# A change to a kernel

A Trainium2 kernel in Tile for eight cores. Each change is traced through the code before it is run; then its result is given, and at the end why.

## The inputs

From the reference program:

~~~python
kernel_name = 'mk_adj_preln_d2_adj_r2_cf1188'
~~~

The reference program's inputs, by name, type and shape, before any split over the cores:

~~~text
x: bfloat16 [2048, 512]
adj: bfloat16 [2048, 2048]
L1_gnn_W: bfloat16 [8, 512, 64]
L1_gnn_a1: bfloat16 [8, 64]
L1_gnn_a2: bfloat16 [8, 64]
L1_gnn_W1: bfloat16 [256, 512]
L1_gnn_b1: bfloat16 [256]
L1_gnn_W2: bfloat16 [128, 256]
L1_gnn_b2: bfloat16 [128]
L1_gnn_W3: bfloat16 [256, 128]
L1_gnn_b3: bfloat16 [256]
L1_gnn_W4: bfloat16 [512, 256]
L1_gnn_b4: bfloat16 [512]
~~~

## The kernel

This version passes the check below.

~~~python
import contextlib
from concourse.libnrt import PhysicalAddress, get_dma_mask_from_physical, logical_to_physical_core_id
from concourse import mybir
import concourse.bass as bass
BF = mybir.dt.bfloat16
F32 = mybir.dt.float32
ALU = mybir.AluOpType
AF = mybir.ActivationFunctionType
AX = mybir.AxisListType
GROUPS = [list(range(8))]
K1 = 8
K2 = 12
P1 = 7
BIG = 1e30
LIMIT = 60.0
NWARM = 18
def input_shard_spec():
    return {}
def kernel(tc, ins, outs):
    nc = tc.nc
    V, A, P, T = nc.vector, nc.scalar, nc.gpsimd, nc.tensor
    x, adj = ins["x"], ins["adj"]
    out = outs[0]
    A.preload_act_table_set("natural_log_exp_and_others")
    def gather(dst, src, i):
        inc = cc.remote_dma_broadcast_einops(dst, src, remote_sem=cc.sems[i], repeat="R p f -> S p R f")
        cc.wait_inc(cc.sems[i], inc, acquire=[dst])
    with contextlib.ExitStack() as es:
        sb = es.enter_context(tc.sbuf_pool(name="sb", bufs=1))
        pt = es.enter_context(tc.psum_pool(name="pt", bufs=2))
        pm = es.enter_context(tc.psum_pool(name="pm", bufs=3))
        pa = es.enter_context(tc.psum_pool(name="pa", bufs=2))
        po = es.enter_context(tc.psum_pool(name="po", bufs=1))
        ident = sb.tile([128, 128], BF, name="ident")
        onesf = sb.tile([128, 128], BF, name="onesf")
        P.memset(onesf[:], 1.0)
        P.affine_select(ident[:], onesf[:], pattern=[[-1, 128]], compare_op=ALU.is_equal, fill=0.0,
                        base=0, channel_multiplier=1)
        stat = sb.tile([128, 8, 4], F32, name="stat")
        zf0 = sb.tile([128, 4096], BF, name="zf0")
        zf1 = sb.tile([128, 4096], BF, name="zf1")
        zf0c = [zf0[:, c * 2048:(c + 1) * 2048].rearrange("p (r f) -> p r f", r=8) for c in range(2)]
        dall = sb.tile([128, 8, 32], F32, name="dall")
        wst = [sb.tile([128, 8, 3, 2, 66], BF, name=f"wst{j}") for j in range(4)]
        cl = sb.tile([128, 8, 128], BF, name="cl")
        P.memset(cl[:], 0.0)
        P.memset(cl[32:33], 1.0)
        fin = [zf0[:].rearrange("p (r f) -> p r f", r=8), zf1[:].rearrange("p (r f) -> p r f", r=8)]
        cc = es.enter_context(tc.collective(replica_groups=GROUPS, sems=12,
                                            shared_outs=[stat[:], zf0[:], zf1[:], dall[:], cl[:], *(w[:] for w in wst)]))
        ET = mybir.EngineType
        es.enter_context(tc.manual_schedule(engines={ET.PE, ET.Activation, ET.DVE, ET.Pool}))
        zeros = sb.tile([128, 512], BF, name="zeros")
        V.memset(zeros[:], 0.0)
        epst = sb.tile([128, 1], F32, name="epst")
        V.memset(epst[:], 1e-5)
        rr = sb.tile([128, 8, 256], BF, name="rr")
        P.memset(rr[:], 0.0)
        P.tensor_scalar(rr[0:8], ident[0:8, 0:8].unsqueeze(2).to_broadcast([8, 8, 256]), -1.0, None, op0=ALU.mult)
        l0_cm = tc.sbuf_pool(name="l0", bufs=1)
        l0 = l0_cm.__enter__()
        row0 = nc.sync.partition_id() * 256
        arow = l0.tile([128, 2, 2048], BF, name="arow")
        acol = l0.tile([128, 16, 256], BF, name="acol")
        xo = sb.tile([128, 2, 512], BF, name="xo")
        xf = l0.tile([128, 16, 512], BF, name="xf")
        nc.sync.dma_start(out=xo[:], in_=x[bass.ds(row0, 256), :].rearrange("(t p) f -> p t f", p=128))
        for q in range(4):
            nc.sync.dma_start(out=arow[:, :, q * 512:(q + 1) * 512],
                              in_=adj[bass.ds(row0, 256), q * 512:(q + 1) * 512].rearrange("(t p) m -> p t m", p=128))
        for q in range(4):
            nc.sync.dma_start(out=acol[:, q * 4:(q + 1) * 4, :],
                              in_=adj[q * 512:(q + 1) * 512, bass.ds(row0, 256)].rearrange("(k p) n -> p k n", p=128))
        def load_x(lo, hi):
            nc.sync.dma_start(out=xf[:, lo:hi, :], in_=x[lo * 128:hi * 128, :].rearrange("(k p) f -> p k f", p=128))
        load_x(0, 4)
        load_x(4, 7)
        o1p = po.tile([128, 2, 256], F32, name="o1p", tag="o1p")
        def warm(n):
            for _ in range(n):
                T.matmul(o1p[:].rearrange("p a n -> p (a n)"), lhsT=zeros[:, 0:128], rhs=zeros[:], start=True, stop=False, skip_group_check=True)
        warm(8)
        st = sb.tile([128, 2, 6], F32, name="st")
        mv = sb.tile([128, 2, 2], F32, name="mv")
        for t in range(2):
            V.bn_stats(st[:, t, :], xo[:, t, :])
            V.bn_aggr(mv[:, t, :], st[:, t, :])
        vare = sb.tile([128, 2], F32, name="vare")
        nmean = sb.tile([128, 2], F32, name="nmean")
        V.tensor_scalar(vare[:], mv[:, :, 1], 1e-5, None, op0=ALU.add)
        sqv = sb.tile([128, 2], F32, name="sqv")
        V.tensor_scalar(nmean[:], mv[:, :, 0], -1.0, None, op0=ALU.mult)
        rsum = sb.tile([128, 2, 5], F32, name="rsum")
        V.memset(rsum[:, :, 4:5], 1.0)
        junk = l0.tile([128, 2, 512], BF, name="junk")
        at = sb.tile([128, 16, 256], BF, name="at")
        sp = l0.tile([128, 16, 256], BF, name="sp")
        rs = sb.tile([128, 2], F32, name="rs")
        tps = []
        degp = pm.tile([128, 2], F32, name="degp", tag="mm")
        T.matmul(degp[:], lhsT=zeros[:, 0:128], rhs=zeros[:, 0:2], start=True, stop=False, skip_group_check=True)
        def sum_cols(q):
            for k in range(q * 4, q * 4 + 4):
                for t in range(2):
                    T.matmul(degp[:, t:t + 1], lhsT=acol[:, k, t * 128:(t + 1) * 128], rhs=onesf[:, 0:1], start=False,
                             stop=k == 15, skip_group_check=True)
        def sum_rows(q):
            A.activation(junk[:, 0, :], arow[:, 0, q * 512:(q + 1) * 512], AF.Copy, scale=0.5, accum_out=rsum[:, 0, q:q + 1])
            V.tensor_scalar(junk[:, 1, :], arow[:, 1, q * 512:(q + 1) * 512], 0.5, 0.0, op0=ALU.mult, op1=ALU.add,
                            accum_out=rsum[:, 1, q:q + 1])
        def turn(q):
            tps.append(pt.tile([128, 4, 256], BF, name="tp", tag="tp"))
            for kk in range(4):
                for t in range(2):
                    k = q * 4 + kk
                    T.transpose(tps[q][:, kk, t * 128:(t + 1) * 128], arow[:, t, k * 128:(k + 1) * 128], ident[:])
        def keep(eng, q):
            (eng.copy if eng is A else eng.tensor_copy)(at[:, q * 4:(q + 1) * 4, :], tps[q][:])
        def add_s(q):
            V.tensor_tensor(sp[:, q * 4:(q + 1) * 4, :], at[:, q * 4:(q + 1) * 4, :], acol[:, q * 4:(q + 1) * 4, :], op=ALU.add)
        sum_rows(0)
        turn(0)
        keep(A, 0)
        sum_rows(1)
        turn(1)
        keep(V, 1)
        sum_rows(2)
        sum_rows(3)
        turn(2)
        sum_cols(0)
        sum_cols(1)
        turn(3)
        sum_cols(2)
        sum_cols(3)
        keep(A, 2)
        V.tensor_reduce(rs[:], rsum[:], axis=AX.X, op=ALU.add)
        A.activation(sqv[:], vare[:], AF.Ln)
        A.activation(sqv[:], sqv[:], AF.Exp, scale=0.5)
        keep(V, 3)
        add_s(0)
        warm(NWARM)
        deg = sb.tile([128, 2], F32, name="deg")
        qq_ = sb.tile([128, 2], F32, name="qq_")
        pay = sb.tile([128, 2, 2], F32, name="pay")
        dinv = sb.tile([128, 2], F32, name="dinv")
        dhal = sb.tile([128, 2], F32, name="dhal")
        V.scalar_tensor_tensor(deg[:], degp[:], 0.5, rs[:], op0=ALU.mult, op1=ALU.add)
        V.scalar_tensor_tensor(qq_[:], deg[:], 1e-30, vare[:], op0=ALU.max, op1=ALU.mult)
        add_s(1)
        A.activation(qq_[:], qq_[:], AF.Ln)
        A.activation(qq_[:], qq_[:], AF.Exp, scale=-0.5)
        V.scalar_tensor_tensor(pay[:, :, 0], deg[:], 0.0, qq_[:], op0=ALU.is_gt, op1=ALU.mult)
        V.tensor_mul(pay[:, :, 1], nmean[:], pay[:, :, 0])
        gather(stat[:], pay[:].rearrange("p t c -> p (t c)"), 0)
        for k in (7, 10, 13):
            V.tensor_copy(xf[:, k, 0:1], pay[:, 0, 0:1])
        add_s(2)
        load_x(7, 10)
        load_x(10, 13)
        load_x(13, 16)
        wsb = sb.tile([128, 4, 8, 64], BF, name="wsb")
        ab = sb.tile([128, 2, 512], BF, name="ab")
        w1 = sb.tile([128, 2, 512], BF, name="w1")
        w2 = sb.tile([128, 256], BF, name="w2")
        w3 = sb.tile([128, 2, 128], BF, name="w3")
        w4 = sb.tile([128, 4, 256], BF, name="w4")
        bb = sb.tile([128, 8], BF, name="bb")
        b4 = sb.tile([128, 512], BF, name="b4")
        for tl in (wsb[:, 0, 0, 0:1], wsb[:, 1, 0, 0:1], wsb[:, 2, 0, 0:1], wsb[:, 3, 0, 0:1], ab[:, 0, 0:1], ab[:, 1, 0:1],
                   w2[:, 0:1], w3[:, 0, 0:1]):
            P.tensor_copy(tl, pay[:, 0, 0:1])
        for kt in range(4):
            nc.sync.dma_start(out=wsb[:, kt], in_=ins["L1_gnn_W"][:, kt * 128:(kt + 1) * 128, :].rearrange("h p d -> p h d"))
        nc.sync.dma_start(out=ab[:, 0, :], in_=ins["L1_gnn_a1"][:, :].flatten().partition_broadcast(128))
        nc.sync.dma_start(out=ab[:, 1, :], in_=ins["L1_gnn_a2"][:, :].flatten().partition_broadcast(128))
        nc.sync.dma_start(out=w2[:], in_=ins["L1_gnn_W2"][:, :])
        nc.sync.dma_start(out=w3[:], in_=ins["L1_gnn_W3"][:, :].rearrange("(t p) f -> p t f", p=128))
        g = l0.tile([128, 16, 512], BF, name="g")
        for k in range(16):
            sc, bi = stat[:, k // 2, (k % 2) * 2:(k % 2) * 2 + 1], stat[:, k // 2, (k % 2) * 2 + 1:(k % 2) * 2 + 2]
            if k in (1, 3, 6, 8, 10, 12, 14):
                A.activation(g[:, k, :], xf[:, k, :], AF.Relu, bias=bi, scale=sc)
                continue
            eng = P if k == 15 else V
            eng.tensor_scalar(g[:, k, :], xf[:, k, :], sc, bi, op0=ALU.mult, op1=ALU.add)
            if k in (0, 2, 15):
                eng.tensor_scalar(g[:, k, :], g[:, k, :], 0.0, None, op0=ALU.max)
            elif k in (5, 9, 13):
                two = g[:, 4:6, :] if k == 5 else g[:, k - 2:k + 1:2, :]
                V.tensor_scalar(two, two, 0.0, None, op0=ALU.max)
            if k == 2:
                add_s(3)
        go = l0.tile([128, 2, 512], BF, name="go")
        V.tensor_mul(dinv[:], sqv[:], pay[:, :, 0])
        V.tensor_scalar(dhal[:], dinv[:], 0.5, None, op0=ALU.mult)
        for t in range(2):
            V.tensor_scalar(go[:, t, :], xo[:, t, :], pay[:, t, 0:1], pay[:, t, 1:2], op0=ALU.mult, op1=ALU.add)
            V.tensor_scalar(go[:, t, :], go[:, t, :], 0.0, dinv[:, t:t + 1], op0=ALU.max, op1=ALU.mult)
        wa = sb.tile([128, 4, 2, 8], BF, name="wa")
        wt = l0.tile([128, 4, 2, 8, 64], BF, name="wt")
        waf = sb.tile([128, 4, 2, 8], F32, name="waf")
        wrep = sb.tile([128, 4, 8, 128], BF, name="wrep")
        def mul_wa(eng, i, c):
            eng.tensor_tensor(wt[:, c, i], wsb[:, c], ab[:, i, :].rearrange("p (h d) -> p h d", h=8), op=ALU.mult)
        def sum_wa(i, c):
            V.tensor_reduce(waf[:, c, i, :], wt[:, c, i], axis=AX.X, op=ALU.add)
        mask = sb.tile([128, 16, 256], BF, name="mask")
        mbias = sb.tile([128, 16 - K2, 256], BF, name="mbias")
        atg = at[:].rearrange("p (r t) n -> p t r n", t=2)
        V.tensor_scalar(mask[:].rearrange("p (t r) n -> p t r n", t=2), atg, 0.0, None, op0=ALU.is_gt)
        V.tensor_scalar(mbias[:], atg[:, 1, K2 - 8:8], 0.0, -BIG, op0=ALU.is_le, op1=ALU.mult)
        zo = [l0.tile([128, 512], BF, name=f"zo{t}") for t in range(2)]
        zps = [pm.tile([128, 512], F32, name="zp", tag="mm") for t in range(2)]
        for t, k in [(t, k) for k in range(8) for t in range(2)] + [(t, k) for t in range(2) for k in range(8, 16)]:
            T.matmul(zps[t][:], lhsT=sp[:, k, t * 128:(t + 1) * 128], rhs=g[:, k, :], start=k == 0, stop=k == 15)
        for t in range(2):
            V.scalar_tensor_tensor(zo[t][:], zps[t][:], dhal[:, t:t + 1], go[:, t, :], op0=ALU.mult, op1=ALU.add)
            if t == 0:
                for c in range(2):
                    gather(zf0c[c], zo[0][:, c * 256:c * 256 + 256], 1 if c == 0 else 10)
            else:
                gather(fin[1], zo[1][:], 2)
                for tl in (w1[:, 0, 0:1], w4[:, 0, 0:1], bb[:, 0:1], bb[:, 2:3], bb[:, 3:4], b4[:, 0:1]):
                    P.tensor_copy(tl, zo[1][:, 0:1])
                nc.sync.dma_start(out=w1[:], in_=ins["L1_gnn_W1"][:, :].rearrange("(t p) f -> p t f", p=128))
                nc.sync.dma_start(out=b4[:], in_=ins["L1_gnn_b4"][:].partition_broadcast(128))
                nc.sync.dma_start(out=w4[:], in_=ins["L1_gnn_W4"][:, :].rearrange("(t p) f -> p t f", p=128))
                nc.sync.dma_start(out=bb[:, 0:2], in_=ins["L1_gnn_b1"][:].rearrange("(t p) -> p t", p=128))
                nc.sync.dma_start(out=bb[:, 2:3], in_=ins["L1_gnn_b2"][:].rearrange("(t p) -> p t", p=128))
                nc.sync.dma_start(out=bb[:, 3:5], in_=ins["L1_gnn_b3"][:].rearrange("(t p) -> p t", p=128))
            for c in (2 * t, 2 * t + 1):
                mul_wa(V, 0, c)
                sum_wa(0, c)
                if t == 0:
                    mul_wa(P, 1, c)
        V.tensor_copy(wa[:, :, 0], waf[:, :, 0])
        P.tensor_copy(wrep[:], wa[:, :, 0, :].unsqueeze(3).to_broadcast([128, 4, 8, 128]))
        for c in range(4):
            if c >= 2:
                mul_wa(V, 1, c)
            sum_wa(1, c)
        V.tensor_copy(wa[:, :, 1], waf[:, :, 1])
        bf32 = sb.tile([128, 5], F32, name="bf32")
        w1t = sb.tile([128, 4, 256], BF, name="w1t")
        w2t = sb.tile([128, 2, 128], BF, name="w2t")
        w3t = sb.tile([128, 256], BF, name="w3t")
        w4t = sb.tile([128, 2, 512], BF, name="w4t")
        tp = pt.tile([128, 4, 128], BF, name="tp2", tag="tp")
        for c in range(2):
            T.transpose(tp[:, c, :], w2[:, c * 128:(c + 1) * 128], ident[:])
            T.transpose(tp[:, 2 + c, :], w3[:, c, :], ident[:])
        A.copy(w2t[:], tp[:, 0:2, :])
        A.copy(w3t[:], tp[:, 2:4, :].rearrange("p a b -> p (a b)"))
        st2 = sb.tile([128, 2, 6], F32, name="st2")
        mv2 = sb.tile([128, 2, 2], F32, name="mv2")
        rs2 = sb.tile([128, 2], F32, name="rs2")
        nb2 = sb.tile([128, 2], F32, name="nb2")
        h2 = sb.tile([128, 2, 512], BF, name="h2")
        h2t = sb.tile([128, 4, 256], BF, name="h2t")
        yps = [pm.tile([128, 512], F32, name="yp", tag="mm") for t in range(2)]
        for t in range(2):
            T.matmul(yps[t][:], lhsT=ident[:], rhs=xo[:, t, :], start=True, stop=False, skip_group_check=True)
        for c in range(2):
            for t in range(2):
                for r in range(8):
                    T.matmul(yps[t][:, c * 256:c * 256 + 256], lhsT=at[:, r * 2, t * 128:(t + 1) * 128], rhs=zf0c[c][:, r, :],
                             start=False, stop=False, skip_group_check=True)
        for t in range(2):
            for r in range(8):
                T.matmul(yps[t][:], lhsT=at[:, r * 2 + 1, t * 128:(t + 1) * 128], rhs=fin[1][:, r, :],
                         start=False, stop=r == 7, skip_group_check=True)
        l0_cm.__exit__(None, None, None)
        at_cm = tc.sbuf_pool(name="att", bufs=1)
        ap_ = at_cm.__enter__()
        wk_cm = tc.sbuf_pool(name="wk", bufs=2)
        wk = wk_cm.__enter__()
        dpt = pm.tile([128, 160], F32, name="dp", tag="mm")
        dp = dpt[:, 0:32].rearrange("p (t h) -> p t h", t=2)
        dtp = dpt[0:8, 32:160]
        rps, wps = {}, {}
        def make_d(t):
            for c in range(4):
                T.matmul(dp[:, t, :], lhsT=h2t[:, c, t * 128:(t + 1) * 128], rhs=wa[:, c].rearrange("p a h -> p (a h)"), start=c == 0, stop=c == 3)
        def make_r(j, ts=(0, 1)):
            if 0 in ts:
                rps[j] = pa.tile([128, 2, 256], F32, name="rp", tag="acc")
            n = slice(ts[0] * 128, ts[-1] * 128 + 128)
            for b in range(2):
                for c in range(4):
                    T.matmul(rps[j][:, b, n], lhsT=wrep[:, c, 2 * j + b, :], rhs=h2t[:, c, n], start=c == 0, stop=c == 3)
        def make_w(g, t):
            if t == 0:
                wps[g] = (pm if g else pt).tile([128, 2, 2, 2, 64], F32, name="wp", tag="mm" if g else "tp")
            for j in range(2):
                for c in range(4):
                    T.matmul(wps[g][:, j, t].rearrange("p a d -> p (a d)"), lhsT=h2t[:, c, t * 128:(t + 1) * 128],
                             rhs=wsb[:, c, g * 4 + j * 2:g * 4 + j * 2 + 2].rearrange("p h d -> p (h d)"), start=c == 0, stop=c == 3)
        def ln_stats(t):
            V.bn_stats(st2[:, t, :], yps[t][:])
            V.bn_aggr(mv2[:, t, :], st2[:, t, :])
            A.activation(rs2[:, t:t + 1], mv2[:, t, 1:2], AF.Ln, bias=epst[:, 0:1])
            A.activation(rs2[:, t:t + 1], rs2[:, t:t + 1], AF.Exp, scale=-0.5)
        def ln_rows(t):
            V.scalar_tensor_tensor(nb2[:, t:t + 1], mv2[:, t, 0:1], -1.0, rs2[:, t:t + 1], op0=ALU.mult, op1=ALU.mult)
            A.activation(h2[:, t, :], yps[t][:], AF.Relu, bias=nb2[:, t:t + 1], scale=rs2[:, t:t + 1])
        def ln_turn(t):
            hp = pt.tile([128, 4, 128], BF, name="tph", tag="tp")
            for c in range(4):
                T.transpose(hp[:, c, :], h2[:, t, c * 128:(c + 1) * 128], ident[:])
            V.tensor_copy(h2t[:, :, t * 128:(t + 1) * 128], hp[:])
        w1p = pa.tile([128, 4, 256], BF, name="w1p", tag="acc")
        w4p = pa.tile([128, 2, 512], BF, name="w4p", tag="acc")
        for c in range(4):
            for t in range(2):
                T.transpose(w1p[:, c, t * 128:(t + 1) * 128], w1[:, t, c * 128:(c + 1) * 128], ident[:])
        ln_stats(0)
        ln_rows(0)
        V.bn_stats(st2[:, 1, :], yps[1][:])
        V.bn_aggr(mv2[:, 1, :], st2[:, 1, :])
        ln_turn(0)
        A.activation(rs2[:, 1:2], mv2[:, 1, 1:2], AF.Ln, bias=epst[:, 0:1])
        A.activation(rs2[:, 1:2], rs2[:, 1:2], AF.Exp, scale=-0.5)
        ln_rows(1)
        V.tensor_copy(w1t[:], w1p[:])
        make_d(0)
        make_r(0, (0,))
        ln_turn(1)
        make_w(0, 0)
        for c in range(2):
            for t in range(4):
                T.transpose(w4p[:, c, t * 128:(t + 1) * 128], w4[:, t, c * 128:(c + 1) * 128], ident[:])
        A.copy(w4t[:], w4p[:])
        make_d(1)
        for c in range(4):
            T.matmul(dtp, lhsT=wa[:, c, 1, :], rhs=h2t[:, c, 128:256], start=c == 0, stop=c == 3)
        clo = sb.tile([8, 128], BF, name="clo")
        dso = sb.tile([128, 2, 16], F32, name="dso")
        vo = sb.tile([128, 2, 8], F32, name="vo")
        co = sb.tile([128, 8], F32, name="co")
        rb = ap_.tile([128, 8, 256], BF, name="rb")
        c2 = ap_.tile([128, 16, 8, 2], BF, name="c2")
        negc = ap_.tile([128, 16, 8], F32, name="negc")
        who = ap_.tile([128, 4, 3, 2, 66], BF, name="who")
        def exp_r(j):
            A.activation(rb[:, 2 * j:2 * j + 2, :], rps[j][:], AF.Exp, scale=-0.8)
            V.tensor_copy(rr[32:33, 2 * j:2 * j + 2, :], rb[32:33, 2 * j:2 * j + 2, :])
        def send_w(j):
            vj = vo[:, :, j * 2:j * 2 + 2].unsqueeze(3)
            V.tensor_tensor(who[:, j, 0:2, :, 0:64], wps[j // 2][:, j % 2], vj.to_broadcast([128, 2, 2, 64]), op=ALU.mult)
            V.tensor_tensor(who[:, j, 2], who[:, j, 1], co[:, j * 2:j * 2 + 2].unsqueeze(2).to_broadcast([128, 2, 66]), op=ALU.mult)
            gather(wst[j][:].rearrange("p r t h d -> p r (t h d)"), who[:, j].rearrange("p t h d -> p (t h d)"), 4 + j)
        V.tensor_copy(dso[:], dp)
        gather(dall[:], dso[:].rearrange("p t h -> p (t h)"), 3)
        V.tensor_scalar(vo[:], dso[:, :, 8:16], 60.0, -60.0, op0=ALU.min, op1=ALU.max)
        A.activation(vo[:], vo[:], AF.Exp, scale=0.2)
        A.activation(clo[:], dtp, AF.Exp, scale=0.8)
        gather(cl[0:8], clo[:], 11)
        A.activation(co[:], dso[:, 1, 8:16], AF.Exp, scale=0.8)
        for j in range(4):
            V.tensor_copy(who[:, j, 0:2, :, 64:66], vo[:, :, j * 2:j * 2 + 2].unsqueeze(3).to_broadcast([128, 2, 2, 2]))
        make_r(0, (1,))
        make_w(0, 1)
        send_w(0)
        exp_r(0)
        for t in range(2):
            A.activation(c2[:, t * 8:t * 8 + 8], dall[:, :, t * 16 + 8:t * 16 + 16].unsqueeze(3).to_broadcast([128, 8, 8, 2]), AF.Exp, scale=0.8)
        V.tensor_scalar(negc[:], c2[:, :, :, 0], -1.0, None, op0=ALU.mult)
        make_r(1)
        make_w(1, 0)
        make_w(1, 1)
        for t in range(2):
            T.matmul(yps[t][:], lhsT=ident[:], rhs=b4[:], start=False, stop=True, skip_group_check=True)
        enct = ap_.tile([128, 4, 256], BF, name="enct")
        accs, ens = {}, {}
        def head(h):
            j, b = h // 2, h % 2
            four = "p k (n two) -> p k n two"
            xd = wk.tile([128, K1, 256], BF, name="xd")
            xa = wk.tile([128, K2 - K1, 256], BF, name="xa")
            qd = wk.tile([128, P1, 256], BF, name="qd", bufs=4)
            qp = wk.tile([128, K2 - P1, 256], BF, name="qp", bufs=4)
            qa = wk.tile([128, 16 - K2, 256], BF, name="qa", bufs=4)
            V.tensor_tensor(xd[:].rearrange(four, two=2),
                            rb[:, h, :].unsqueeze(1).to_broadcast([128, K1, 256]).rearrange(four, two=2),
                            c2[:, 0:K1, h, :].unsqueeze(2).to_broadcast([128, K1, 128, 2]), op=ALU.max)
            if h < 2:
                send_w(h + 1)
            V.tensor_tensor(qd[:], xd[:, 0:P1], mask[:, 0:P1], op=ALU.mult)
            for k in range(K1, K2):
                A.activation(xa[:, k - K1, :], rb[:, h, :], AF.Relu, bias=negc[:, k, h:h + 1])
            P.tensor_tensor(qp[:, 0:K1 - P1], xd[:, P1:K1], mask[:, P1:K1], op=ALU.mult)
            P.tensor_tensor(qp[:, K1 - P1:K2 - P1], xa[:], mask[:, K1:K2], op=ALU.mult)
            for k in range(K2, 16, 2):
                gp = pt.tile([128, 2, 256], F32, name="gp", tag="tp")
                T.matmul(gp[:].rearrange("p a n -> p (a n)"), lhsT=ident[:], rhs=mbias[:, k - K2:k - K2 + 2].rearrange("p a n -> p (a n)"),
                         start=True, stop=False, skip_group_check=True)
                for i in range(2):
                    T.matmul(gp[:, i, :], lhsT=cl[:, k + i - 8, :], rhs=rr[:, h, :], start=False, stop=True, skip_group_check=True)
                A.activation(qa[:, k - K2:k - K2 + 2, :], gp[:], AF.Relu)
            def mm(part):
                if b == 0 and part == 0:
                    accs[j] = pa.tile([128, 2, 2, 65], F32, name="acc", tag="acc")
                    T.matmul(accs[j][:].rearrange("p a t d -> p (a t d)"), lhsT=zeros[:, 0:128], rhs=zeros[:, 0:260], start=True, stop=False, skip_group_check=True)
                acc = accs[j]
                for t in range(2) if part == 0 else ():
                    ns = slice(t * 128, (t + 1) * 128)
                    for k in range(K1, 16):
                        T.matmul(acc[:, b, t, :], lhsT=mask[:, k, ns], rhs=wst[j][:, k % 8, 2, b, 0:65],
                                 start=False, stop=False, skip_group_check=True)
                for t in range(2):
                    for k in [*range(P1), *range(K2, 16)] if part == 0 else range(P1, K2):
                        q, i = (qd, k) if k < P1 else (qp, k - P1) if k < K2 else (qa, k - K2)
                        ns = slice(t * 128, (t + 1) * 128)
                        T.matmul(acc[:, b, t, :], lhsT=q[:, i, ns], rhs=wst[j][:, k % 8, k // 8, b, 0:65],
                                 start=False, stop=k == K2 - 1, skip_group_check=True)
            return mm
        zzs, ees, ens, tps = {}, {}, {}, {}
        far = sb.tile([128, 4], F32, name="far")
        bad = sb.tile([128, 1], BF, name="bad")
        flag = sb.tile([1, 1], mybir.dt.int32, name="flag")
        def check_range():
            V.tensor_reduce(far[:, 0:1], dall[:].rearrange("p r c -> p (r c)"), axis=AX.X, op=ALU.max, apply_absolute_value=True)
        def check_rows():
            V.tensor_reduce(far[:, 1:2], accs[0][:, 0, :, 64], axis=AX.X, op=ALU.min)
            V.tensor_scalar(far[:, 2:3], far[:, 1:2], 0.0, None, op0=ALU.is_le)
            V.scalar_tensor_tensor(bad[:], far[:, 0:1], LIMIT, far[:, 2:3], op0=ALU.is_gt, op1=ALU.add)
        def sum_bad():
            fp = pm.tile([1, 1], F32, name="fp", tag="mm")
            T.matmul(fp[:], lhsT=onesf[:, 0:1], rhs=bad[:], start=True, stop=True)
            V.tensor_copy(flag[:], fp[:])
        def slow_attention(sl):
            identf = sl.tile([128, 128], F32, name="identf")
            onesl = sl.tile([128, 128], F32, name="onesl")
            diag = sl.tile([128, 4, 128], F32, name="diag")
            yes = sl.tile([128, 2048], F32, name="yes")
            no = sl.tile([128, 2048], F32, name="no")
            e = sl.tile([128, 2048], F32, name="e")
            pr = sl.tile([128, 2048], BF, name="pr")
            prt = sl.tile([128, 4, 128], BF, name="prt")
            iv = sl.tile([128, 8, 2, 8], F32, name="iv")
            top = sl.tile([128, 4], F32, name="top")
            zs = sl.tile([128, 64], F32, name="zs")
            es_ = sl.tile([128, 64], F32, name="es_")
            ens_ = sl.tile([128, 2, 64], BF, name="ens_")
            V.tensor_copy(identf[:], ident[:])
            V.memset(onesl[:], 1.0)
            dv = dall[:].rearrange("p r (t c) -> p r t c", t=2)[:, :, :, 8:16]
            V.tensor_scalar(iv[:], dv, 60.0, -60.0, op0=ALU.min, op1=ALU.max)
            A.activation(iv[:], iv[:], AF.Exp, scale=-0.2)
            for t in range(2):
                for q in range(4):
                    mp = pt.tile([128, 4, 128], BF, name="mkp", tag="tp")
                    for kk in range(4):
                        T.transpose(mp[:, kk], mask[:, q * 4 + kk, t * 128:t * 128 + 128], ident[:])
                    V.tensor_copy(yes[:, q * 512:q * 512 + 512], mp[:].rearrange("p a m -> p (a m)"))
                V.tensor_scalar(no[:], yes[:], 1.0, 9e15, op0=ALU.subtract, op1=ALU.mult)
                for h in range(8):
                    j, b = h // 2, h % 2
                    for q in range(4):
                        ep = pt.tile([128, 512], F32, name="ep", tag="tp")
                        for kk in range(4):
                            i = q * 4 + kk
                            V.tensor_scalar(diag[:, kk], identf[:], dv[:, i % 8, i // 8, h:h + 1], None, op0=ALU.mult)
                        T.matmul(ep[:], lhsT=onesl[:], rhs=diag[:].rearrange("p a m -> p (a m)"), start=True, stop=True)
                        V.tensor_scalar(e[:, q * 512:q * 512 + 512], ep[:], dso[:, t, h:h + 1], None, op0=ALU.add)
                    V.scalar_tensor_tensor(e[:], e[:], 0.2, e[:], op0=ALU.mult, op1=ALU.max)
                    V.tensor_tensor(e[:], e[:], yes[:], op=ALU.mult)
                    V.tensor_tensor(e[:], e[:], no[:], op=ALU.add)
                    V.tensor_reduce(top[:, 0:1], e[:], axis=AX.X, op=ALU.max)
                    V.tensor_scalar(e[:], e[:], top[:, 0:1], None, op0=ALU.subtract)
                    A.activation(pr[:], e[:], AF.Exp, accum_out=top[:, 1:2])
                    zp = pa.tile([128, 64], F32, name="zps", tag="acc")
                    for q in range(4):
                        pp = pt.tile([128, 4, 128], BF, name="pp", tag="tp")
                        for kk in range(4):
                            i = q * 4 + kk
                            T.transpose(pp[:, kk], pr[:, i * 128:i * 128 + 128], ident[:])
                            V.tensor_scalar(prt[:, kk], pp[:, kk], iv[:, i % 8, i // 8, h:h + 1], None, op0=ALU.mult)
                            T.matmul(zp[:], lhsT=prt[:, kk], rhs=wst[j][:, i % 8, i // 8, b, 0:64], start=i == 0, stop=i == 15)
                    V.reciprocal(top[:, 2:3], top[:, 1:2])
                    V.tensor_scalar(zs[:], zp[:], top[:, 2:3], None, op0=ALU.mult)
                    V.tensor_scalar(es_[:], zs[:], 0.0, None, op0=ALU.min)
                    A.activation(es_[:], es_[:], AF.Exp)
                    V.scalar_tensor_tensor(ens_[:, b], es_[:], -1.0, zs[:], op0=ALU.add, op1=ALU.max)
                    if b:
                        pe_ = pa.tile([128, 128], BF, name="pe_", tag="acc")
                        T.transpose(pe_[:], ens_[:].rearrange("p a d -> p (a d)"), ident[:])
                        A.copy(enct[:, j, t * 128:t * 128 + 128], pe_[:])
            for o in range(2):
                for j in range(4):
                    T.matmul(o1p[:, o, :], lhsT=w1t[:, j, o * 128:(o + 1) * 128], rhs=enct[:, j, :], start=j == 0, stop=j == 3, skip_group_check=True)
        def norm_a(j):
            acc = accs[j]
            rd = wk.tile([128, 2, 2], F32, name="rd")
            zz = zzs[j] = wk.tile([128, 2, 2, 64], F32, name="zz")
            ee = ees[j] = wk.tile([128, 2, 2, 64], F32, name="ee")
            V.reciprocal(rd[:], acc[:, :, :, 64])
            V.tensor_tensor(zz[:].rearrange("p t a d -> p a t d"), acc[:, :, :, 0:64], rd[:].unsqueeze(3).to_broadcast([128, 2, 2, 64]), op=ALU.mult)
            V.tensor_scalar(ee[:], zz[:], 0.0, None, op0=ALU.min)
        def norm_b(j):
            A.activation(ees[j][:], ees[j][:], AF.Exp)
        def norm_c(j):
            en = ens[j] = wk.tile([128, 2, 2, 64], BF, name="en")
            V.scalar_tensor_tensor(en[:], ees[j][:], -1.0, zzs[j][:], op0=ALU.add, op1=ALU.max)
        def norm_d(j):
            tp = tps[j] = pm.tile([128, 256], BF, name="tpe", tag="mm")
            for t in range(2):
                T.transpose(tp[:, t * 128:(t + 1) * 128], ens[j][:, t].rearrange("p a d -> p (a d)"), ident[:])
        def norm_e(j):
            A.copy(enct[:, j, :], tps[j][:])
        def norm_f(j):
            for o in range(2):
                T.matmul(o1p[:, o, :], lhsT=w1t[:, j, o * 128:(o + 1) * 128], rhs=enct[:, j, :], start=False, stop=j == 3, skip_group_check=True)
        mms = {}
        for h in range(8):
            if h >= 4 and h % 2 == 0:
                norm_b((h - 4) // 2)
            if h >= 6 and h % 2 == 0:
                norm_e((h - 6) // 2)
            mms[h] = head(h)
            if h == 0:
                exp_r(1)
                make_r(2)
                V.tensor_copy(bf32[:], bb[:, 0:5])
            elif h == 1:
                exp_r(2)
                make_r(3)
                send_w(3)
            elif h == 2:
                exp_r(3)
                check_range()
            elif h == 4:
                check_rows()
                sum_bad()
            elif h == 7:
                unsafe = nc.values_load(flag[:], engines=[ET.PE, ET.Activation, ET.DVE], min_val=0, max_val=256)
            if h >= 2:
                mms[h - 2](1)
            if h >= 3 and h % 2:
                norm_a((h - 3) // 2)
            if h >= 1:
                mms[h - 1](0)
            if h >= 5 and h % 2:
                norm_d((h - 5) // 2)
            if h >= 4 and h % 2 == 0:
                norm_c((h - 4) // 2)
            if h >= 6 and h % 2 == 0:
                norm_f((h - 6) // 2)
        norm_e(1)
        mms[6](1)
        norm_f(1)
        norm_b(2)
        norm_c(2)
        mms[7](0)
        norm_d(2)
        mms[7](1)
        norm_e(2)
        norm_f(2)
        norm_a(3)
        norm_b(3)
        norm_c(3)
        norm_d(3)
        norm_e(3)
        norm_f(3)
        wk_cm.__exit__(None, None, None)
        o1 = ap_.tile([128, 2, 256], BF, name="o1")
        o2 = ap_.tile([128, 256], BF, name="o2")
        o3 = ap_.tile([128, 2, 256], BF, name="o3")
        def mlp():
            A.activation(o1[:, 0, :], o1p[:, 0, :], AF.Relu, bias=bf32[:, 0:1])
            V.tensor_scalar(o1[:, 1, :], o1p[:, 1, :], bf32[:, 1:2], 0.0, op0=ALU.add, op1=ALU.max)
            mp = pm.tile([128, 256], F32, name="mp", tag="mm")
            for c in range(2):
                T.matmul(mp[:], lhsT=w2t[:, c, :], rhs=o1[:, c, :], start=c == 0, stop=c == 1)
            A.activation(o2[:, 0:128], mp[:, 0:128], AF.Relu, bias=bf32[:, 2:3])
            V.tensor_scalar(o2[:, 128:256], mp[:, 128:256], bf32[:, 2:3], 0.0, op0=ALU.add, op1=ALU.max)
            for o in range(2):
                mp = pt.tile([128, 256], F32, name="mp", tag="tp")
                T.matmul(mp[:], lhsT=w3t[:, o * 128:(o + 1) * 128], rhs=o2[:], start=True, stop=True)
                if o == 0:
                    A.activation(o3[:, o, :], mp[:], AF.Relu, bias=bf32[:, 3 + o:4 + o])
                else:
                    V.tensor_scalar(o3[:, o, :], mp[:], bf32[:, 3 + o:4 + o], 0.0, op0=ALU.add, op1=ALU.max)
            for t in range(2):
                for c in range(2):
                    T.matmul(yps[t][:], lhsT=o3[:, c, t * 128:(t + 1) * 128], rhs=w4t[:, c, :], start=False, stop=c == 1, skip_group_check=True)
            A.copy(fin[0][:, 0, :], yps[0][:])
            V.tensor_copy(fin[1][:, 0, :], yps[1][:])
        with tc.If(unsafe == 0, preferred_fallthrough_block=True) as usual:
            mlp()
        with usual.Else():
            with tc.sbuf_pool(name="sl", bufs=1) as sl:
                slow_attention(sl)
            mlp()
        orow = out[:, :].rearrange("(r t p) f -> p r t f", p=128, t=2)
        for t in range(2):
            nc.sync.dma_start(out=orow[:, 0, t, :], in_=fin[t][:, 0, :])
        for arm in tc.SwitchCoreId([ET.Pool], n=128):
            node, here, rank = arm.node_id_4, int(arm) % 128, arm.logical % 8
            def physical(r):
                return logical_to_physical_core_id(arm.logical - rank + r, node, trn_type="TRN2")
            root = PhysicalAddress.from_phys(physical(0), node_id=node)
            for t in range(2):
                if rank:
                    cc.remote_dma(fin[t][:, rank, :], fin[t][:, 0, :], remote_sem=cc.sems[8 + t], pid=root.pnc, routing_id=root.rid,
                                  dma_engine_mask=get_dma_mask_from_physical(here, physical(0)))
                else:
                    inc = sum(get_dma_mask_from_physical(physical(r), here).bit_count() for r in range(1, 8))
                    cc.wait_inc(cc.sems[8 + t], inc, acquire=[fin[t][:, 1:8, :]])
        for t in range(2):
            nc.sync.dma_start(out=orow[:, 1:8, t, :], in_=fin[t][:, 1:8, :])
        at_cm.__exit__(None, None, None)
~~~

## The check

Each version is built for the chip and then run in the instruction-level simulator with its race detector on. The run must end, and the outputs must be finite and agree with the reference within bounds. A version can fail by a data race, a semaphore race, a deadlock, NaN or inf, wrong values, a read of memory that it has not written, or a refusal by the build. The simulator fills memory that was never written with NaN and refuses most reads of bytes that still belong to an earlier tile. Tile gives a tile its slot at its first write; tiles of one tag take their slots in the order in which the code first writes them, while other ready work may be reordered; a deadlock over slots is found when the kernel is built.

## Change 1, to the kernel above

~~~diff
--- before.py
+++ after.py
@@ -427,7 +427,7 @@
         def sum_bad():
             fp = pm.tile([1, 1], F32, name="fp", tag="mm")
             T.matmul(fp[:], lhsT=onesf[:, 0:1], rhs=bad[:], start=True, stop=True)
-            V.tensor_copy(flag[:], fp[:])
+            return fp
         def slow_attention(sl):
             identf = sl.tile([128, 128], F32, name="identf")
             onesl = sl.tile([128, 128], F32, name="onesl")
@@ -529,15 +529,16 @@
             elif h == 2:
                 exp_r(3)
                 check_range()
-            elif h == 4:
-                check_rows()
-                sum_bad()
             elif h == 7:
                 unsafe = nc.values_load(flag[:], engines=[ET.PE, ET.Activation, ET.DVE], min_val=0, max_val=256)
             if h >= 2:
                 mms[h - 2](1)
+            if h == 5:
+                fp = sum_bad()
             if h >= 3 and h % 2:
                 norm_a((h - 3) // 2)
+            if h == 5:
+                V.tensor_copy(flag[:], fp[:])
             if h >= 1:
                 mms[h - 1](0)
             if h >= 5 and h % 2:
@@ -546,6 +547,8 @@
                 norm_c((h - 4) // 2)
             if h >= 6 and h % 2 == 0:
                 norm_f((h - 6) // 2)
+            if h == 4:
+                check_rows()
         norm_e(1)
         mms[6](1)
         norm_f(1)
~~~

### Trace

1. Hunks, in order.
 - `sum_bad`: drops `V.tensor_copy(flag[:], fp[:])` and returns `fp` (PSUM pool `pm`, tag "mm", [1,1] F32).
 - Head loop: the h == 4 branch with `check_rows()` and `sum_bad()` goes. `fp = sum_bad()` comes at h == 5 after `mms[3](1)`, and the copy to `flag` comes after `norm_a(1)`.
 - `check_rows()` comes at the end of h == 4. It touches `accs[0]` (pool `pa`, tag "acc", bufs=2), `far` and `bad`.

2. Is `accs[0]` complete and still live at the moved `check_rows`? `mms[0](0)` runs at h=1 and creates `accs[0]`. `mms[0](1)` and `mms[1](0)` run at h=2, and `mms[1](1)` at h=3. The column read, `accs[0][:, 0, :, 64]`, belongs to b=0 and is final after h=2. The "acc" tiles continue with `accs[1]` at h=3 (`mms[2](0)`) and `accs[2]` at h=5 (`mms[4](0)`). With two slots, `accs[2]` takes the slot of `accs[0]`. `check_rows` at the end of h=4 is still written before that first write, and it is a reader the slot release must wait for. Had it moved past `mms[4](0)`, the read would have hit a reused slot; it did not.

3. Can that wait form a cycle? In h=5, after head(5)'s own matmuls, PE issues `mms[3](1)`, the `fp` matmul, `mms[4](0)`, then `norm_d(0)`. The first write of `accs[2]` waits for DVE's `norm_a(0)` (h=3) and `check_rows` (h=4). On DVE, `check_rows` follows head(4)'s vector work and `norm_c(0)`. `norm_c(0)` needs `norm_b(0)`, which ACT issues at the start of h=4, before head(4)'s activations; that in turn needs only `norm_a(0)`. None of these needs a PE instruction from h=5 at or after `mms[4](0)`. No cycle here.

4. Slots of tag "mm", bufs=3: degp, two zp, two yp, dp, wp for g=1, fp, then the four tpe. Both `yps` stay live to the end, through `mlp`, so dp, wp, fp and each tpe share one remaining slot. `fp` needs wp released: its last readers are `send_w(2)` inside head(1) and `send_w(3)` at h=1, both DVE and long before h=5. That slot is then free.

5. Does `fp` now block `norm_d(0)`? Its tpe is the next "mm" tile, first written in h=5 after `mms[4](0)`, so it waits for `V.tensor_copy(flag[:], fp[:])`. On DVE that copy stands after head(5) and `norm_a(1)`. `norm_a(1)` reads `accs[1]`, whose last matmul is in `mms[3](1)`, issued on PE before `fp`. Its `rd`, `zz` and `ee` are second uses under bufs=2, so they need no earlier release. Head(5)'s vector work needs `qd` with bufs=4: head 5 reuses head 1's buffer, read last by `mms[1](1)` in h=3. So the copy depends only on PE work before `norm_d(0)`. The order fp, tpe0, tpe1 is unchanged, since h=5 places `sum_bad` ahead of `norm_d(0)`. The wait closes.

6. Are producers of `bad` in order? `far[:, 0:1]` comes from `check_range` at h=2; `far[:, 1:2]`, `far[:, 2:3]` and `bad` come in `check_rows` at h=4. The matmul on `bad` is at h=5. All DVE reads after DVE writes, and the PE read, are dependencies Tile tracks. The single [1,1] output has start=True and its own bank; the Trainium skill says such a matmul clears `has_written` bits in the whole bank over the quadrants written. Does another open group share it? The `yps` groups occupy their own banks under separate tiles, so no.

7. Is `fp` bound at the copy? `fp = sum_bad()` and the copy both test h == 5, in that order within one trip. DVE reading F32 PSUM and writing int32 SBUF `flag` is the same legal operation as before, only displaced.

8. Is `flag` written before its read? `values_load(flag[:])` is at h == 7, after the h == 5 copy in program order. PE, ACT and DVE wait there for a copy that depends on no h=7 instruction. On DVE the copy is two trips earlier. `unsafe` is still defined before `tc.If`.

9. Does removing the `elif h == 4` break the chain? `elif h == 2` is followed directly by `elif h == 7`; h=4 matches none and needs none. Values are the same: the same column, limit and sum, so the branch selected does not change.

10. Forecast: a pass. The riskiest access is the later `check_rows` read of `accs[0]`, closed by `mms[4](0)` being first written only in h=5. Next is the longer hold of `fp` on the one free "mm" slot, closed by the flag copy preceding `norm_d(0)` and depending only on earlier PE work.

Verdict before the run: it passes the check (chance of passing: 95 in 100).

### Result

The version passed the check.

## Why change 1 passed

A near version deadlocked:

~~~text
concourse.bass_interp.DeadlockException: Deadlock detected!
Tile fp_1109 (needed by I-1110, InstMatmult from kernel.py::429) is waiting for a slot of tag 'mm' of pool 'pm' (bufs=3); all of that tag's slots are held by tpe_1106, yp_464, yp_465.
If the tiles on a line above must be live at the same time, raise bufs= for their tag or give some of them another tag.
Core 0, ins I-1111, InstTensorCopy from kernel.py::430 deadlocked waiting for instruction I-1110, InstMatmult from kernel.py::429 to complete in instruction I-1111
Core 0, ins I-1112, InstActivation from kernel.py::501 deadlocked waiting for instruction I-1111, InstTensorCopy from kernel.py::430 to start in instruction I-1112
[cut]
~~~

From that version to this one:

~~~diff
--- before.py
+++ after.py
@@ -428,5 +428,5 @@
             fp = pm.tile([1, 1], F32, name="fp", tag="mm")
             T.matmul(fp[:], lhsT=onesf[:, 0:1], rhs=bad[:], start=True, stop=True)
-            A.copy(flag[:], fp[:])
+            return fp
         def slow_attention(sl):
             identf = sl.tile([128, 128], F32, name="identf")
@@ -534,6 +534,10 @@
             if h >= 2:
                 mms[h - 2](1)
+            if h == 5:
+                fp = sum_bad()
             if h >= 3 and h % 2:
                 norm_a((h - 3) // 2)
+            if h == 5:
+                V.tensor_copy(flag[:], fp[:])
             if h >= 1:
                 mms[h - 1](0)
@@ -546,6 +550,4 @@
             if h == 4:
                 check_rows()
-            elif h == 5:
-                sum_bad()
         norm_e(1)
         mms[6](1)
~~~

The weak place is tag "mm" of `pm`, `bufs=3`. Two slots stay with `yps` until the last lines of `mlp`, so `fp` and every `tpe` take turns in the third.

In this version `fp = sum_bad()` stands in trip 5 before `norm_d(0)`, so `fp` is first written ahead of the first `tpe`. Its only reader, `V.tensor_copy(flag[:], fp[:])`, comes after `norm_a(1)`. That needs `accs[1]`, finished by `mms[3](1)`, which PE issues before the `fp` matmul. The copy therefore ends without anything PE issues later, and `norm_d(0)` gets the slot.

The near version called `sum_bad()` at the end of trip 5, after `norm_d(0)`. The message names the holders: `tpe_1106`, `yp_464`, `yp_465`. The reader that frees that `tpe` is `A.copy(enct[:, j, :], tps[j][:])` in `norm_e(0)`, called only in trip 6. But `A.copy(flag[:], fp[:])` stood ahead of it on ACT's queue, waiting for the `fp` matmul, which waited for the slot. The later `InstActivation` waits behind that copy. The rule comes from the message and the code: a tile needs a free slot of its tag at its first write, and where `manual_schedule` fixes the engine's order and no other slot of the tag can come free, the reader that frees it must not be queued behind that tile's own consumers.

On a chip. No chip run of this version is shown, and a pass in the simulator leaves that open.

The trace in hindsight. The forecast was right. Steps 4 and 5 decide it: one free "mm" slot, `fp` ahead of the first `tpe`, and a flag copy that needs no later PE work.

Step 4 is incomplete, in "degp, two zp, two yp, dp, wp for g=1, fp, then the four tpe": the tag also takes `mp` in `mlp`, written after the last `tpe`; this changes nothing.

Step 3 is incomplete in "needs only `norm_a(0)`": that is the only data it needs, but `norm_b(0)` also stands behind earlier ACT work in queue order. That work needs nothing from trip 5, so the cycle stays absent.

Step 2 is false in "the read would have hit a reused slot": a tile keeps its slot until all its readers are done.

Step 5 is false in "read last by `mms[1](1)` in h=3": part 1 reads only `qp`, and `qd` of head 1 is read by `mms[1](0)` in trip 2. That is earlier still, so the conclusion stands.

The result settles the slot doubts of steps 3 and 5, and the moved read of `accs[0]` in step 2.

To carry over. When a tile's first write moves in a tag whose other slots are held for long, find the reader that frees the remaining slot and check that it is not queued behind a consumer of the moved tile.
